# A change to a kernel

A Trainium2 kernel in Tile for eight cores. Each change is traced through the code before it is run; then its result is given, and at the end why.

## The inputs

From the reference program:

~~~python
kernel_name = 'mk_conv_attn_hybrid_d2_conv_nhwc96_b0d37e'
~~~

The reference program's inputs, by name, type and shape, before any split over the cores:

~~~text
x: bfloat16 [4, 64, 64, 96]
L0_conv_ln_gamma: bfloat16 [96]
L0_conv_ln_beta: bfloat16 [96]
L0_conv_W_in: bfloat16 [96, 4896]
L0_conv_b_in: bfloat16 [4896]
L0_conv_W_out: bfloat16 [96, 96]
L0_conv_b_out: bfloat16 [96]
L1_attn_Wqkv: bfloat16 [96, 288]
L1_attn_bqkv: bfloat16 [288]
L1_attn_Wff: bfloat16 [96, 96]
L1_attn_bff: bfloat16 [96]
L1_ffn_W1: bfloat16 [384, 96]
L1_ffn_b1: bfloat16 [384]
L1_ffn_W2: bfloat16 [96, 384]
L1_ffn_b2: bfloat16 [96]
~~~

## The kernel

This version passes the check below.

~~~python
import numpy as np
import ml_dtypes
import concourse.bass as bass
from concourse import mybir
from concourse.libnrt import get_dma_mask_from_physical, logical_to_physical_core_id
from concourse.libnrt import PhysicalAddress
BF = mybir.dt.bfloat16
F32 = mybir.dt.float32
F16 = mybir.dt.float16
U16 = mybir.dt.uint16
AL = mybir.AluOpType
AF = mybir.ActivationFunctionType
ET = mybir.EngineType
LNEXP = "natural_log_exp_and_others"
NU = 24
C = 96
H = 48
T = 4096
CH = 512
NCH = T // CH
NG = 4
GRP = 512
MAGIC = float(3 * 2 ** 30)
def input_shard_spec():
    return {"x": (("core_a", "core_b"), None, None, None)}
def _tables():
    bf = np.zeros((128, 128 + 144 + 96 + 96 + 64 + 96 + 64 * 12), np.float32)
    off = {}
    pos = 0
    def put(name, arr):
        nonlocal pos
        off[name] = (pos, arr.shape[0], arr.shape[1])
        bf[: arr.shape[0], pos:pos + arr.shape[1]] = arr
        pos += arr.shape[1]
    put("ident", np.eye(128, dtype=np.float32))
    ind = np.zeros((128, 144), np.float32)
    for cg in range(3):
        for p in range(128):
            ind[p, cg * 48 + cg * 16 + p // 8] = 1.0
    put("ind", ind)
    j = -1.0 / 96.0
    jhi = float(np.float32(j).astype(ml_dtypes.bfloat16))
    put("jhi", np.full((96, 96), jhi, np.float32))
    put("jlo", np.full((96, 96), j - jhi, np.float32))
    oh = np.zeros((96, 64), np.float32)
    for k in range(8):
        oh[:, k * 8 + k] = 1.0
    put("oh", oh)
    hm = np.zeros((96, 96), np.float32)
    for h in range(6):
        hm[h * 16:(h + 1) * 16, h * 16:(h + 1) * 16] = 0.25
    put("hm", hm)
    sel = np.zeros((8, 8 * 96), np.float32)
    for k in range(8):
        sel[k, k * 96:(k + 1) * 96] = 1.0
    put("sel", sel)
    f = np.zeros((96, 288), np.float32)
    f[:, 0:96] = np.eye(96) - 1.0 / 96.0
    for c in range(96):
        g = c // 3
        f[g * 3:(g + 1) * 3, 96 + c] = 1.0 / 3.0
    f[:, 192:288] = np.eye(96)
    return bf.astype(ml_dtypes.bfloat16), off, f
def kernel(tc, ins, outs):
    nc = tc.nc
    out = outs[0]
    x = ins["x"]
    tab, off, ftab = _tables()
    tab_d = nc.inline_tensor(tab, name="tab_bf")
    ftab_d = nc.inline_tensor(ftab, name="tab_f32")
    one_d = (nc.inline_tensor(np.ones((1, T), ml_dtypes.bfloat16), name="one_bf"),
             nc.inline_tensor(np.ones((1, T), np.float16), name="one_hf"))
    W_in, b_in = ins["L0_conv_W_in"], ins["L0_conv_b_in"]
    with (
        tc.sbuf_pool(name="const", bufs=1) as cp,
        tc.sbuf_pool(name="work", bufs=2) as wp,
    ):
        yo = cp.tile([H, NG * GRP], BF, name="yo")
        s1o = cp.tile([C, C], BF, name="s1o")
        gath = cp.tile([128, 8, NG, 384], BF, name="gath")
        with tc.collective(
            replica_groups=[list(range(8))],
            shared_outs=[yo[:], s1o[:], gath[:]],
            sems=6 + NG,
        ) as cc, tc.manual_schedule():
            body(nc, tc, cc, ins, out, x, tab, off, tab_d, ftab_d, one_d, W_in, b_in,
                 cp, wp, yo, s1o, gath)
def peer(arm, rank):
    logical = arm.logical - arm.logical % 8 + rank
    phys = logical_to_physical_core_id(logical, arm.node_id_4)
    pa = PhysicalAddress.from_phys(phys, node_id=arm.node_id_4)
    return pa, get_dma_mask_from_physical(arm.pa.phys, phys)
def body(nc, tc, cc, ins, out, x, tab, off, tab_d, ftab_d, one_d, W_in, b_in,
         cp, wp, yo, s1o, gath):
    nc.scalar.preload_act_table_set(LNEXP)
    tabs = cp.tile([128, tab.shape[1]], BF, name="tabs")
    nc.sync.dma_start(out=tabs[:, 0:128], in_=tab_d[:, 0:128])
    xt = cp.tile([128, 8, 4, C], BF, name="xt")
    xv = x.rearrange("b h w c -> (b h w) c").rearrange("(m p j) c -> p m j c", p=128, j=4)
    for i, eng in enumerate((nc.scalar, nc.sync, nc.scalar, nc.sync)):
        eng.dma_start(out=xt[:, 2 * i:2 * i + 2], in_=xv[:, 2 * i:2 * i + 2])
    nc.scalar.dma_start(out=tabs[:, 128:], in_=tab_d[:, 128:])
    ftabs = cp.tile([C, 288], F32, name="ftabs")
    nc.gpsimd.dma_start(out=ftabs[:], in_=ftab_d[:, :])
    def K(name):
        o, r, n = off[name]
        return tabs[0:r, o:o + n]
    ident = K("ident")
    i96 = ident[0:C, 0:C]
    hb_sp = nc.sync.partition_id() % 2
    hb_pe = nc.tensor.partition_id() % 2
    NW = 3 * H + 3 * 768
    W = cp.tile([C + 1, NW], BF, name="W")
    b_in2 = b_in.rearrange("(o n) -> o n", o=1)
    big_in = W_in[:, 3 * C:].rearrange("c (k n) -> c k n", k=3)
    big_b = b_in2[:, 3 * C:].rearrange("c (k n) -> c k n", k=3)
    for base, dst in ((2 * C, 0), (0, H)):
        nc.sync.dma_start(out=W[0:C, dst:dst + H], in_=W_in[:, bass.ds(hb_sp * H + base, H)])
        nc.sync.dma_start(out=W[C:C + 1, dst:dst + H], in_=b_in2[:, bass.ds(hb_sp * H + base, H)])
    Wv = W[:, 3 * H:].rearrange("c (k n) -> c k n", k=3)
    nc.sync.dma_start(out=Wv[0:C], in_=big_in[:, :, bass.ds(hb_sp * 768, 768)])
    nc.sync.dma_start(out=Wv[C:C + 1], in_=big_b[:, :, bass.ds(hb_sp * 768, 768)])
    nc.sync.dma_start(out=W[0:C, 2 * H:3 * H], in_=W_in[:, bass.ds(hb_sp * H + C, H)])
    nc.sync.dma_start(out=W[C:C + 1, 2 * H:3 * H], in_=b_in2[:, bass.ds(hb_sp * H + C, H)])
    AO, BO, CO = 3 * H, 3 * H + 768, 3 * H + 1536
    xT = cp.tile([C + 1, T], BF, name="xT")
    xn = cp.tile([C + 1, T], F16, name="xn")
    ua = cp.tile([C + 1, NG * GRP], BF, name="ua")
    nc.gpsimd.dma_start(out=xT[C:C + 1, :], in_=one_d[0][:, :])
    nc.gpsimd.dma_start(out=xn[C:C + 1, :], in_=one_d[1][:, :])
    gam8 = cp.tile([8, C], BF, name="gam8")
    nc.gpsimd.dma_start(out=gam8[:], in_=ins["L0_conv_ln_gamma"].rearrange("(o n) -> o n", o=1).to_broadcast([8, C]))
    betab = cp.tile([C, 1], BF, name="betab")
    nc.gpsimd.dma_start(out=betab[:], in_=ins["L0_conv_ln_beta"].rearrange("(n o) -> n o", o=1))
    w1 = cp.tile([128, 3, C], BF, name="w1")
    nc.gpsimd.dma_start(out=w1[:], in_=ins["L1_ffn_W1"].rearrange("(b p) c -> p b c", p=128))
    w2 = cp.tile([C, 384], BF, name="w2")
    nc.gpsimd.dma_start(out=w2[:], in_=ins["L1_ffn_W2"][:, :])
    b1 = cp.tile([128, 3, 1], BF, name="b1")
    nc.gpsimd.dma_start(out=b1[:], in_=ins["L1_ffn_b1"].rearrange("(b p o) -> p b o", p=128, o=1))
    b2 = cp.tile([128, C], BF, name="b2")
    nc.gpsimd.dma_start(out=b2[:], in_=ins["L1_ffn_b2"].rearrange("(o n) -> o n", o=1).to_broadcast([128, C]))
    Ib = cp.tile([C + 1, C], BF, name="Ib")
    nc.gpsimd.dma_start(out=Ib[0:C, :], in_=tab_d[0:C, 0:C])
    nc.gpsimd.dma_start(out=Ib[C:C + 1, :], in_=ins["L0_conv_b_out"].rearrange("(o n) -> o n", o=1))
    Wqkv = cp.tile([C + 1, 288], BF, name="Wqkv")
    nc.gpsimd.dma_start(out=Wqkv[0:C, :], in_=ins["L1_attn_Wqkv"][:, :])
    nc.gpsimd.dma_start(out=Wqkv[C:C + 1, :], in_=ins["L1_attn_bqkv"].rearrange("(o n) -> o n", o=1))
    Wff = cp.tile([C, C], BF, name="Wff")
    nc.gpsimd.dma_start(out=Wff[:], in_=ins["L1_attn_Wff"][:, :])
    bff = cp.tile([1, C], BF, name="bff")
    nc.gpsimd.dma_start(out=bff[:], in_=ins["L1_attn_bff"].rearrange("(o n) -> o n", o=1))
    nc.gpsimd.dma_start(out=ua[C:C + 1, :], in_=one_d[0][:, 0:NG * GRP])
    Wo = cp.tile([H, 2, C], BF, name="Wo")
    nc.sync.dma_start(out=Wo[:, 0, :], in_=ins["L0_conv_W_out"][bass.ds(hb_sp * H, H), :])
    nc.sync.dma_start(out=Wo[:, 1, :], in_=ins["L0_conv_W_out"][bass.ds(H - hb_sp * H, H), :])
    eps = cp.tile([128, 2], F32, name="eps")
    nc.vector.memset(eps[:, 0:1], 1e-5)
    nc.vector.memset(eps[:, 1:2], 1e-3)
    ones = cp.tile([128, 512], BF, name="ones")
    nc.vector.memset(ones[:], 1.0)
    onef = cp.tile([1, C], F32, name="onef")
    nc.vector.memset(onef[:], 1.0)
    du = cp.tile([C, T + 1], F16, name="du")
    nc.vector.memset(du[:, 0:1], 0.0)
    gd = cp.tile([H, T], F16, name="gd")
    ysb = cp.tile([H, 2, NG * GRP], BF, name="ysb")
    tsb = cp.tile([C, NG * GRP], BF, name="tsb")
    M = cp.tile([C + 1, C], BF, name="M")
    W1T = cp.tile([C, 3, 128], F16, name="W1T")
    W2T = cp.tile([128, 3, C], F16, name="W2T")
    b1f = cp.tile([128, 3], F32, name="b1f")
    b2h = cp.tile([128, C], F16, name="b2h")
    WqT = cp.tile([C, C + 1], BF, name="WqT")
    s1 = cp.tile([C, C], BF, name="s1")
    n1 = cp.tile([C, C], BF, name="n1")
    e97 = cp.tile([1, C + 1], BF, name="e97")
    nc.vector.memset(e97[:], 0.0)
    nc.vector.memset(e97[:, C:C + 1], 1.0)
    def q_mul(ap16):
        u = ap16.bitcast(U16)
        nc.vector.tensor_scalar(u, u, MAGIC, MAGIC, AL.add, AL.subtract)
    def norm(src, dst, n, alloc, between):
        hold = {}
        def one():
            zc = alloc([C, n], "zc")
            nc.tensor.matmul(zc[:], i96, src, start=True, stop=False)
            nc.tensor.matmul(zc[:], K("jhi"), src, start=False, stop=False)
            nc.tensor.matmul(zc[:], K("jlo"), src, start=False, stop=True)
            hold["sq"] = sq = wp.tile([C, n], BF, name="sq2")
            nc.scalar.activation(sq[:], zc[:], AF.Square)
            hold["zs"] = zs = wp.tile([C, n], BF, name="zs")
            nc.vector.tensor_copy(zs[:], zc[:])
        def two():
            vs = alloc([1, n], "vv")
            nc.tensor.matmul(vs[:], ones[0:C, 0:1], hold["sq"][:], start=True, stop=True)
            lv = wp.tile([1, n], F32, name="lv2", bufs=1)
            nc.scalar.activation(lv[:], vs[:], AF.Ln, bias=eps[0:1, 0:1], scale=1.0 / 96.0)
            hold["rf"] = rf = wp.tile([1, n], F16, name="rf2")
            nc.scalar.activation(rf[:], lv[:], AF.Exp, scale=-0.5)
        def three():
            rb = alloc([C, n], "rb")
            nc.tensor.matmul(rb[:], oneh[0:1, 0:C], hold["rf"][:], start=True, stop=True)
            nc.vector.tensor_tensor(dst, hold["zs"][:], rb[:], AL.mult)
        return one, two, three
    oneh = cp.tile([1, C], F16, name="oneh")
    nc.vector.memset(oneh[:], 1.0)
    with (
        tc.psum_pool(name="psb", bufs=2) as psb,
        tc.psum_pool(name="psm", bufs=1) as psm,
    ):
        scan_phase(**{k: v for k, v in locals().items()})
    with tc.psum_pool(name="pst", bufs=1) as pst:
        tail_phase(**{k: v for k, v in locals().items() if k not in ("psb", "psm")})
def scan_phase(nc, tc, cc, ins, cp, wp, psb, psm, yo, s1o, xt, K, ident, i96, hb_pe, W, AO, BO, CO,
               gam8, betab, Wo, Ib, Wqkv, Wff, bff, w1, w2, b1, b2, eps, ones, xT, xn, ua, du, gd, ysb, tsb,
               M, W1T, W2T, b1f, b2h, WqT, s1, n1, e97, q_mul, norm, ftabs, **_):
    def big(shape, dt, name):
        return psb.tile(shape, dt, name=name, tag="big")
    def misc(shape, name, dt=F32):
        return psm.tile(shape, dt, name=name, tag="misc", bufs=2)
    def warm(n):
        p = misc([128, CH], "warm")
        for _ in range(n):
            nc.tensor.matmul(p[:], ones[:, 0:128], ones[:], start=True, stop=True)
    warm(7)
    bst = cp.tile([C, 8, 6], F32, name="bst")
    for m in range(8):
        tp = big([C, 4, 128], BF, "tp") if m % 2 else misc([C, 4, 128], "tp", BF)
        for j in range(4):
            nc.tensor.transpose(tp[:, j, :], xt[:, m, j, :], ident)
        nc.vector.bn_stats(bst[:, m, :], tp[:].rearrange("c j p -> c (j p)"))
        nc.scalar.copy(xT[0:C, m * CH:(m + 1) * CH].rearrange("c (p j) -> c j p", j=4), tp[:])
    warm(8)
    st = cp.tile([C, 8], F32, name="st")
    nc.vector.bn_aggr(st[:, 0:2], bst[:].rearrange("c a b -> c (a b)"))
    nc.vector.scalar_tensor_tensor(st[:, 1:2], st[:, 0:1], st[:, 0:1], st[:, 1:2], AL.mult, AL.add)
    gs = misc([C, 2], "gs")
    nc.tensor.matmul(gs[:], ftabs[:, 96:192], st[:, 0:2], start=True, stop=True)
    nc.vector.tensor_copy(st[:, 2:4], gs[:])
    nc.vector.scalar_tensor_tensor(st[:, 4:5], st[:, 2:3], st[:, 2:3], st[:, 3:4], AL.mult, AL.subtract)
    nc.scalar.activation(st[:, 5:6], st[:, 4:5], AF.Ln, bias=eps[0:C, 0:1], scale=-1.0)
    nc.scalar.activation(st[:, 6:7], st[:, 5:6], AF.Exp, scale=-0.5)
    W1 = cp.tile([C + 1, C], F16, name="Wcen")
    nc.vector.scalar_tensor_tensor(st[:, 7:8], st[:, 2:3], -1.0, st[:, 6:7], AL.mult, AL.mult)
    nc.vector.tensor_scalar(W1[0:C, :], ftabs[:, 0:96], st[:, 6:7], None, AL.mult)
    po = misc([1, C], "po")
    nc.tensor.matmul(po[:], st[:, 7:8], ftabs[:, 0:96], start=True, stop=True)
    nc.vector.tensor_copy(W1[C:C + 1, :], po[:])
    selg = cp.tile([8, 8, C], F16, name="selg")
    nc.gpsimd.tensor_tensor(selg[:], K("sel").rearrange("p (a b) -> p a b", a=8),
                            gam8[:, None, :].to_broadcast([8, 8, C]), AL.mult)
    betaf = cp.tile([C, 1], F32, name="betaf")
    nc.gpsimd.tensor_copy(betaf[:], betab[:])
    oh = K("oh").rearrange("p (a b) -> p a b", a=8)
    vs = psm.tile([8, CH], F32, name="vs", tag="kv", bufs=1)
    for i in range(4):
        zp = big([C, 2, CH], F32, "zp")
        for j in range(2):
            m = 2 * i + j
            nc.tensor.matmul(zp[:, j, :], W1[:], xT[:, m * CH:(m + 1) * CH], start=True, stop=True)
        sq = wp.tile([C, 2, CH], BF, name="sq")
        nc.scalar.activation(sq[:], zp[:], AF.Square)
        nc.vector.tensor_copy(xn[0:C, 2 * i * CH:2 * (i + 1) * CH].rearrange("c (a b) -> c a b", a=2), zp[:])
        for j in range(2):
            m = 2 * i + j
            nc.tensor.matmul(vs[:], oh[:, m, :], sq[:, j, :], start=(m == 0), stop=(m == 7))
    warm(6)
    lv = wp.tile([8, CH], F32, name="lv", bufs=1)
    nc.scalar.activation(lv[:], vs[:], AF.Ln, bias=eps[0:8, 1:2], scale=1.0 / 96.0)
    rf = wp.tile([8, CH], F16, name="rf", bufs=1)
    nc.scalar.activation(rf[:], lv[:], AF.Exp, scale=-0.5)
    w1h = cp.tile([128, 3, C], F16, name="w1h")
    w1b = cp.tile([128, 3, C], BF, name="w1b")
    w2h = cp.tile([C, 384], F16, name="w2h")
    w2b = cp.tile([C, 384], BF, name="w2b")
    b1h = cp.tile([128, 3], F16, name="b1h")
    for h_, o_ in ((w1h[:], w1[:]), (w2h[:], w2[:]), (b1h[:], b1[:, :, 0]), (b2h[:], b2[:])):
        nc.vector.tensor_copy(h_, o_)
    for h_ in (w1h, w2h, b1h, b2h):
        q_mul(h_[:])
    nc.vector.tensor_copy(w1b[:], w1h[:])
    nc.vector.tensor_copy(w2b[:], w2h[:])
    nc.vector.tensor_copy(b1f[:], b1h[:])
    def weights(b):
        tp = misc([C, 128], "tw1", BF)
        nc.tensor.transpose(tp[:], w1b[:, b, :], ident)
        nc.scalar.copy(W1T[:, b, :], tp[:])
        tp2 = misc([128, C], "tw2", BF)
        nc.tensor.transpose(tp2[:], w2b[:, b * 128:(b + 1) * 128], i96)
        nc.scalar.copy(W2T[:, b, :], tp2[:])
    def wq():
        tq = misc([C, C + 1], "tq", BF)
        nc.tensor.transpose(tq[:], Wqkv[:, 0:C], ident[0:C + 1, 0:C + 1])
        nc.scalar.copy(WqT[:], tq[:])
    def scale(m):
        sl = slice(m * CH, (m + 1) * CH)
        rb = misc([C, CH], "rb")
        nc.tensor.matmul(rb[:], selg[:, m, :], rf[:], start=True, stop=True)
        nc.vector.tensor_tensor(xn[0:C, sl], xn[0:C, sl], rb[:], AL.mult)
        eng = nc.vector if m == 0 else nc.gpsimd
        eng.tensor_scalar(xn[0:C, sl], xn[0:C, sl], 1.0, betaf[:], AL.mult, AL.add)
    def delta(m):
        sl = slice(m * CH, (m + 1) * CH)
        dup = misc([C, CH], "dup")
        nc.tensor.matmul(dup[:], W[:, 0:C], xn[:, sl], start=True, stop=True)
        nc.scalar.copy(du[:, m * CH + 1:(m + 1) * CH + 1], dup[:])
    def gate(m):
        sl = slice(m * CH, (m + 1) * CH)
        gp = misc([H, CH], "gp")
        nc.tensor.matmul(gp[:], W[:, C:C + H], xn[:, sl], start=True, stop=True)
        gsb = wp.tile([H, CH], F16, name="gsb")
        nc.scalar.activation(gsb[:], gp[:], AF.Sigmoid)
        nc.vector.tensor_tensor(gd[:, sl], gsb[:], du[0:H, m * CH + 1:(m + 1) * CH + 1], AL.mult)
    rows = {}
    def spread(m):
        c0 = m * CH
        dbc = wp.tile([128, 3, CH], F16, name="dbc")
        ubc = wp.tile([128, 3, CH], F16, name="ubc")
        for cg in range(3):
            nc.sync.dma_start(out=dbc[:, cg, :],
                              in_=du[cg * 16:(cg + 1) * 16, c0:c0 + CH].rearrange("(a o) t -> a o t", o=1).to_broadcast([16, 8, CH]))
            nc.sync.dma_start(out=ubc[:, cg, :],
                              in_=du[H + cg * 16:H + (cg + 1) * 16, c0 + 1:c0 + 1 + CH].rearrange("(a o) t -> a o t", o=1).to_broadcast([16, 8, CH]))
        rows[m] = dbc, ubc
    ind = K("ind").rearrange("p (a b) -> p a b", a=3)
    xTv = xT[:].rearrange("c (k h w) -> c k h w", h=2, w=256)
    a_s, b_s, c_s, ap_, bp_, g_, cg_, yp_ = ({} for _ in range(8))
    def proj(k):
        m, cg = divmod(k, 3)
        c0 = m * CH
        for base, name, dst, bufs in ((AO, "pa", a_s, 3), (BO, "pb", b_s, 3), (CO, "pc", c_s, 4)):
            p = big([128, 2, CH], F32, name)
            for sh in range(2):
                o = base + cg * 256 + sh
                nc.tensor.matmul(p[:, sh, :], W[:, o:o + 255:2], xn[:, c0:c0 + CH], start=True, stop=True)
            dst[k] = wp.tile([128, 2, CH], F16, name=name + "s", bufs=bufs)
            nc.scalar.copy(dst[k][:], p[:])
    def mul_a(k):
        m, cg = divmod(k, 3)
        ap_[k] = wp.tile([128, 2, CH], F16, name="ap_")
        nc.vector.tensor_tensor(ap_[k][:], a_s.pop(k)[:], rows[m][0][:, cg:cg + 1, :].to_broadcast([128, 2, CH]), AL.mult)
    def mul_b(k):
        m, cg = divmod(k, 3)
        bp_[k] = wp.tile([128, 2, CH], F16, name="bp_", bufs=3)
        nc.gpsimd.tensor_tensor(bp_[k][:], b_s.pop(k)[:], rows[m][1][:, cg:cg + 1, :].to_broadcast([128, 2, CH]), AL.mult)
    def scan(k, sh):
        if sh == 0:
            g_[k] = wp.tile([128, 2, CH], BF, name="g%d" % (k % 3))
        init = 0.0 if k < 3 else g_[k - 3][:, sh, CH - 1:CH]
        nc.vector.tensor_tensor_scan(g_[k][:, sh, :], ap_[k][:, sh, :], bp_[k][:, sh, :], init, AL.mult, AL.add)
    def mul_c(k):
        cg_[k] = wp.tile([128, 2, CH], BF, name="cgp", bufs=3)
        eng = nc.vector if k % 3 == 0 else nc.gpsimd
        eng.tensor_tensor(cg_[k][:], c_s.pop(k)[:], g_[k][:], AL.mult)
    def total(k):
        m, cg = divmod(k, 3)
        if cg == 0:
            yp_[m] = psm.tile([H, CH], F32, name="yp", tag="y", bufs=1)
        for sh in range(2):
            nc.tensor.matmul(yp_[m][:], ind[:, cg, :], cg_[k][:, sh, :],
                             start=(cg == 0 and sh == 0), stop=(cg == 2 and sh == 1))
    def finish(m):
        c0 = m * CH
        nc.vector.tensor_tensor(ysb[:, :, m * 256:(m + 1) * 256],
                                yp_[m][:].rearrange("c (h w) -> c h w", h=2),
                                gd[:, c0:c0 + CH].rearrange("c (h w) -> c h w", h=2), AL.mult)
    def send(idx, k0, k1):
        cs = slice(k0 * 256, k1 * 256)
        for arm in tc.SwitchCoreId([ET.Pool], n=128):
            r = arm.logical % 8
            pa, mask = peer(arm, r ^ 1)
            cc.remote_dma(yo[:, cs], ysb[:, 1 - r % 2, cs], remote_sem=cc.sems[idx],
                          pid=pa.pnc, routing_id=pa.rid, dma_engine_mask=mask)
    def arrive(idx, k0, k1):
        cs = slice(k0 * 256, k1 * 256)
        cc.wait_inc(cc.sems[idx], 16, acquire=[yo[:, cs]])
    kvp = [None]
    def post(k0, k1):
        n = (k1 - k0) * 256
        cs = slice(k0 * 256, k1 * 256)
        nt = n // 128
        hold = {}
        def first():
            tp = misc([C, n], "tps")
            nc.tensor.matmul(tp[:], Ib[:], xTv[:, k0:k1, bass.ds(hb_pe, 1), :], start=True, stop=False)
            nc.tensor.matmul(tp[:], Wo[:, 0, :], ysb[:, bass.ds(hb_pe, 1), cs], start=False, stop=False)
            nc.tensor.matmul(tp[:], Wo[:, 1, :], yo[:, cs], start=False, stop=True)
            nc.scalar.copy(tsb[:, cs], tp[:])
        def kv():
            kvs = hold["kvs"] = wp.tile([128, 4, 192], BF, name="kvs")
            for q in range(nt // 2):
                kvt = misc([128, 384], "kvt")
                for s in range(2):
                    o = k0 * 256 + (2 * q + s) * 128
                    nc.tensor.matmul(kvt[:, s * 192:(s + 1) * 192], ua[:, o:o + 128], Wqkv[:, C:3 * C],
                                     start=True, stop=True)
                nc.scalar.copy(kvs[:, 2 * q:2 * q + 2, :], kvt[:].rearrange("p (s e) -> p s e", s=2))
        def outer():
            if kvp[0] is None:
                kvp[0] = psm.tile([C, C], F32, name="kvp", tag="kv", bufs=1)
            kvs = hold["kvs"]
            for s in range(nt):
                nc.tensor.matmul(kvp[0][:], kvs[:, s, 96:192], kvs[:, s, 0:96],
                                 start=(k0 == 0 and s == 0), stop=(k1 == 8 and s == nt - 1))
        return [first, *norm(tsb[:, cs], ua[0:C, cs], n, misc, None), kv, outer]
    jobs = {}
    def at(slot, fn, *args):
        jobs.setdefault(slot, []).append((fn, args))
    for m in range(2, 8):
        at(m - 2, scale, m)
    for m in range(2, 8):
        at(m - 1, delta, m)
        at(3 * m - 3, spread, m)
    for m in range(8):
        at(m, gate, m)
    for b in range(3):
        at(8 + b, weights, b)
    at(11, wq)
    at(7, nc.scalar.preload_act_table_set, LNEXP)
    plan = [(0, 0, 2, 8), (1, 2, 4, 14), (2, 4, 6, 20), (3, 6, 7, 23), (4, 7, 8, 25)]
    for idx, k0, k1, s0 in plan:
        at(s0, send, idx, k0, k1)
        at(s0 + 1, arrive, idx, k0, k1)
        for i, fn in enumerate(post(k0, k1)):
            at(s0 + 2 + i, fn)
    scale(0)
    delta(0)
    spread(0)
    scale(1)
    delta(1)
    proj(0)
    proj(1)
    spread(1)
    mul_b(0)
    mul_a(0)
    last = max(jobs)
    for k in range(last + 1):
        if 0 <= k - 2 < NU:
            total(k - 2)
        if k + 2 < NU:
            proj(k + 2)
        if k < NU:
            scan(k, 0)
        if k + 1 < NU:
            mul_b(k + 1)
            mul_a(k + 1)
        if k < NU:
            scan(k, 1)
        if 0 <= k - 1 < NU:
            mul_c(k - 1)
        if 0 <= k - 2 < NU and (k - 2) % 3 == 2:
            finish((k - 2) // 3)
        for fn, args in jobs.get(k, ()):
            fn(*args)
    nc.vector.tensor_tensor(s1[:], kvp[0][:], K("hm"), AL.mult)
    for arm in tc.SwitchCoreId([ET.Pool], n=128):
        pa, mask = peer(arm, (arm.logical % 8) ^ 1)
        cc.remote_dma(s1o[:], s1[:], remote_sem=cc.sems[5], pid=pa.pnc, routing_id=pa.rid, dma_engine_mask=mask)
    cc.wait_inc(cc.sems[5], 16, acquire=[s1o[:]])
    n1p = misc([C, C], "n1p")
    nc.tensor.matmul(n1p[:], s1[:], Wff[:], start=True, stop=False)
    nc.tensor.matmul(n1p[:], s1o[:], Wff[:], start=False, stop=True)
    nc.vector.tensor_copy(n1[:], n1p[:])
    mp = misc([C + 1, C], "mp")
    nc.tensor.matmul(mp[:], WqT[:], n1[:], start=True, stop=False)
    nc.tensor.matmul(mp[:], e97[:], bff[:], start=False, stop=True)
    nc.vector.tensor_copy(M[:], mp[:])
def tail_phase(nc, tc, cc, out, cp, wp, pst, gath, i96, tsb, ua, M, W1T, W2T, b1f, b2h, q_mul, norm, **_):
    ov = out.rearrange("b h w c -> b (h w c)").rearrange("b (k h q e) -> b k h q e", k=8, h=2, q=64)
    def alloc(shape, name):
        return pst.tile(shape, F32, name=name)
    def group(grp):
        gs_ = slice(grp * GRP, (grp + 1) * GRP)
        t2 = wp.tile([C, GRP], BF, name="t2", bufs=4)
        xq = wp.tile([C, GRP], F16, name="xq")
        hold = {}
        def start():
            t2p = alloc([C, GRP], "t2p")
            nc.tensor.matmul(t2p[:], i96, tsb[:, gs_], start=True, stop=False)
            nc.tensor.matmul(t2p[:], M[:], ua[:, gs_], start=False, stop=True)
            nc.scalar.copy(t2[:], t2p[:])
        one, two, three = norm(t2[:], xq[:], GRP, alloc, None)
        def quant():
            three()
            q_mul(xq[:])
        def hidden():
            h1 = wp.tile([128, 3, GRP], F16, name="h1", bufs=1)
            h2 = hold["h2"] = wp.tile([128, 3, GRP], F16, name="h2")
            for b in range(3):
                hp = pst.tile([128, GRP], F32, name="hp", bufs=2)
                nc.tensor.matmul(hp[:], W1T[:, b, :], xq[:], start=True, stop=True)
                nc.scalar.copy(h1[:, b, :], hp[:])
                nc.vector.tensor_scalar(h2[:, b, :], h1[:, b, :], b1f[:, b:b + 1], 0.0, AL.add, AL.max)
            q_mul(h2[:])
        def final():
            h2 = hold["h2"]
            yq = alloc([128, 4, C], "yq")
            for j in range(4):
                for b in range(3):
                    nc.tensor.matmul(yq[:, j, :], h2[:, b, j:GRP:4], W2T[:, b, :], start=(b == 0), stop=(b == 2))
            y1 = wp.tile([128, 4, C], F16, name="y1")
            nc.scalar.copy(y1[:], yq[:])
            rs = alloc([128, 4, C], "rs")
            for j in range(4):
                nc.tensor.matmul(rs[:, j, :], t2[:, j:GRP:4], i96, start=True, stop=True)
            y2 = wp.tile([128, 4, C], F16, name="y2")
            nc.vector.tensor_tensor(y2[:], y1[:], b2h[:, None, :].to_broadcast([128, 4, C]), AL.add)
            fin = hold["fin"] = wp.tile([128, 384], BF, name="fin", bufs=4)
            nc.vector.tensor_tensor(fin[:].rearrange("p (a b) -> p a b", a=4), rs[:], y2[:], AL.add)
        def ship():
            fin = hold["fin"]
            sem = cc.sems[6 + grp]
            for arm in tc.SwitchCoreId([ET.Pool, ET.SP], n=128):
                r = arm.logical % 8
                if r == 0:
                    cnt = 0
                    for s in range(1, 8):
                        ps = logical_to_physical_core_id(arm.logical + s, arm.node_id_4)
                        cnt += bin(get_dma_mask_from_physical(ps, arm.pa.phys)).count("1")
                    cc.wait_inc(sem, cnt, acquire=[gath[:]])
                    for s in range(8):
                        src = fin[:] if s == 0 else gath[:, s, grp, :]
                        for kk in range(2):
                            nc.sync.dma_start(out=ov[s // 2, 2 * grp + kk, s % 2],
                                              in_=src[kk * 64:(kk + 1) * 64, :])
                else:
                    pa, mask = peer(arm, 0)
                    cc.remote_dma(gath[:, r, grp, :], fin[:], remote_sem=sem,
                                  pid=pa.pnc, routing_id=pa.rid, dma_engine_mask=mask)
        return [start, one, two, quant, hidden, final, ship]
    stages = [group(grp) for grp in range(NG)]
    for step in range(NG + 6):
        for grp in range(NG):
            if 0 <= step - grp < 7:
                stages[grp][step - grp]()
~~~

## The check

Each version is built for the chip and then run in the instruction-level simulator with its race detector on. The run must end, and the outputs must be finite and agree with the reference within bounds. A version can fail by a data race, a semaphore race, a deadlock, NaN or inf, wrong values, a read of memory that it has not written, or a refusal by the build. The simulator fills memory that was never written with NaN and refuses most reads of bytes that still belong to an earlier tile. Tile gives a tile its slot at its first write; tiles of one tag take their slots in the order in which the code first writes them, while other ready work may be reordered; a deadlock over slots is found when the kernel is built. The race detector takes semaphore waits and drains, with what follows from them, as order. Queue order serves between TensorE's matmuls and transposes, except in the row-tile case below; on another engine it does not order a compute instruction's write after an earlier compute instruction's read, whatever the distance. It also counts as data races, when nothing orders them, two engines on one PSUM bank and 32-partition quadrant, reads included; two matmuls from different row tiles of one tiling mode into one bank and quadrant; and two Pool instructions in which different Q7 cores both read or both write the same 16 partitions, the cores being counted from each operand's start partition. A wait on an engine's compute instruction covers its earlier compute instructions. Most reads of SBUF or PSUM bytes last written under another tensor's name are refused, padding included.

## Change 1, to the kernel above

~~~diff
--- before.py
+++ after.py
@@ -110,7 +110,8 @@
     hb_sp = nc.sync.partition_id() % 2
     hb_pe = nc.tensor.partition_id() % 2
     NW = 3 * H + 3 * 768
-    W = cp.tile([C + 1, NW], BF, name="W")
+    W = cp.tile([128, NW], BF, name="W")
+    nc.vector.memset(W[C:128, :], 0.0)
     b_in2 = b_in.rearrange("(o n) -> o n", o=1)
     big_in = W_in[:, 3 * C:].rearrange("c (k n) -> c k n", k=3)
     big_b = b_in2[:, 3 * C:].rearrange("c (k n) -> c k n", k=3)
@@ -123,11 +124,11 @@
     nc.sync.dma_start(out=W[0:C, 2 * H:3 * H], in_=W_in[:, bass.ds(hb_sp * H + C, H)])
     nc.sync.dma_start(out=W[C:C + 1, 2 * H:3 * H], in_=b_in2[:, bass.ds(hb_sp * H + C, H)])
     AO, BO, CO = 3 * H, 3 * H + 768, 3 * H + 1536
-    xT = cp.tile([C + 1, T], BF, name="xT")
-    xn = cp.tile([C + 1, T], F16, name="xn")
-    ua = cp.tile([C + 1, NG * GRP], BF, name="ua")
-    nc.gpsimd.dma_start(out=xT[C:C + 1, :], in_=one_d[0][:, :])
-    nc.gpsimd.dma_start(out=xn[C:C + 1, :], in_=one_d[1][:, :])
+    xT = cp.tile([128, T], BF, name="xT")
+    xn = cp.tile([128, T], F16, name="xn")
+    nc.vector.memset(xT[C:128, :], 1.0)
+    nc.vector.memset(xn[C:128, :], 1.0)
+    ua = cp.tile([128, NG * GRP], BF, name="ua")
     gam8 = cp.tile([8, C], BF, name="gam8")
     nc.gpsimd.dma_start(out=gam8[:], in_=ins["L0_conv_ln_gamma"].rearrange("(o n) -> o n", o=1).to_broadcast([8, C]))
     betab = cp.tile([C, 1], BF, name="betab")
@@ -140,17 +141,19 @@
     nc.gpsimd.dma_start(out=b1[:], in_=ins["L1_ffn_b1"].rearrange("(b p o) -> p b o", p=128, o=1))
     b2 = cp.tile([128, C], BF, name="b2")
     nc.gpsimd.dma_start(out=b2[:], in_=ins["L1_ffn_b2"].rearrange("(o n) -> o n", o=1).to_broadcast([128, C]))
-    Ib = cp.tile([C + 1, C], BF, name="Ib")
+    Ib = cp.tile([128, C], BF, name="Ib")
+    nc.vector.memset(Ib[C:128, :], 0.0)
     nc.gpsimd.dma_start(out=Ib[0:C, :], in_=tab_d[0:C, 0:C])
     nc.gpsimd.dma_start(out=Ib[C:C + 1, :], in_=ins["L0_conv_b_out"].rearrange("(o n) -> o n", o=1))
-    Wqkv = cp.tile([C + 1, 288], BF, name="Wqkv")
+    Wqkv = cp.tile([128, 288], BF, name="Wqkv")
+    nc.vector.memset(Wqkv[C:128, :], 0.0)
     nc.gpsimd.dma_start(out=Wqkv[0:C, :], in_=ins["L1_attn_Wqkv"][:, :])
     nc.gpsimd.dma_start(out=Wqkv[C:C + 1, :], in_=ins["L1_attn_bqkv"].rearrange("(o n) -> o n", o=1))
     Wff = cp.tile([C, C], BF, name="Wff")
     nc.gpsimd.dma_start(out=Wff[:], in_=ins["L1_attn_Wff"][:, :])
     bff = cp.tile([1, C], BF, name="bff")
     nc.gpsimd.dma_start(out=bff[:], in_=ins["L1_attn_bff"].rearrange("(o n) -> o n", o=1))
-    nc.gpsimd.dma_start(out=ua[C:C + 1, :], in_=one_d[0][:, 0:NG * GRP])
+    nc.vector.memset(ua[C:128, :], 1.0)
     Wo = cp.tile([H, 2, C], BF, name="Wo")
     nc.sync.dma_start(out=Wo[:, 0, :], in_=ins["L0_conv_W_out"][bass.ds(hb_sp * H, H), :])
     nc.sync.dma_start(out=Wo[:, 1, :], in_=ins["L0_conv_W_out"][bass.ds(H - hb_sp * H, H), :])
@@ -166,7 +169,8 @@
     gd = cp.tile([H, T], F16, name="gd")
     ysb = cp.tile([H, 2, NG * GRP], BF, name="ysb")
     tsb = cp.tile([C, NG * GRP], BF, name="tsb")
-    M = cp.tile([C + 1, C], BF, name="M")
+    M = cp.tile([128, C], BF, name="M")
+    nc.vector.memset(M[C:128, :], 0.0)
     W1T = cp.tile([C, 3, 128], F16, name="W1T")
     W2T = cp.tile([128, 3, C], F16, name="W2T")
     b1f = cp.tile([128, 3], F32, name="b1f")
@@ -184,9 +188,8 @@
         hold = {}
         def one():
             zc = alloc([C, n], "zc")
-            nc.tensor.matmul(zc[:], i96, src, start=True, stop=False)
-            nc.tensor.matmul(zc[:], K("jhi"), src, start=False, stop=False)
-            nc.tensor.matmul(zc[:], K("jlo"), src, start=False, stop=True)
+            nc.tensor.matmul(zc[:], P16[:], src, start=True, stop=True)
+            yield
             hold["sq"] = sq = wp.tile([C, n], BF, name="sq2")
             nc.scalar.activation(sq[:], zc[:], AF.Square)
             hold["zs"] = zs = wp.tile([C, n], BF, name="zs")
@@ -194,6 +197,7 @@
         def two():
             vs = alloc([1, n], "vv")
             nc.tensor.matmul(vs[:], ones[0:C, 0:1], hold["sq"][:], start=True, stop=True)
+            yield
             lv = wp.tile([1, n], F32, name="lv2", bufs=1)
             nc.scalar.activation(lv[:], vs[:], AF.Ln, bias=eps[0:1, 0:1], scale=1.0 / 96.0)
             hold["rf"] = rf = wp.tile([1, n], F16, name="rf2")
@@ -201,8 +205,11 @@
         def three():
             rb = alloc([C, n], "rb")
             nc.tensor.matmul(rb[:], oneh[0:1, 0:C], hold["rf"][:], start=True, stop=True)
+            yield
             nc.vector.tensor_tensor(dst, hold["zs"][:], rb[:], AL.mult)
         return one, two, three
+    P16 = cp.tile([C, C], F16, name="P16")
+    nc.vector.tensor_copy(P16[:], ftabs[:, 0:96])
     oneh = cp.tile([1, C], F16, name="oneh")
     nc.vector.memset(oneh[:], 1.0)
     with (
@@ -241,7 +248,8 @@
     nc.vector.scalar_tensor_tensor(st[:, 4:5], st[:, 2:3], st[:, 2:3], st[:, 3:4], AL.mult, AL.subtract)
     nc.scalar.activation(st[:, 5:6], st[:, 4:5], AF.Ln, bias=eps[0:C, 0:1], scale=-1.0)
     nc.scalar.activation(st[:, 6:7], st[:, 5:6], AF.Exp, scale=-0.5)
-    W1 = cp.tile([C + 1, C], F16, name="Wcen")
+    W1 = cp.tile([128, C], F16, name="Wcen")
+    nc.vector.memset(W1[C:128, :], 0.0)
     nc.vector.scalar_tensor_tensor(st[:, 7:8], st[:, 2:3], -1.0, st[:, 6:7], AL.mult, AL.mult)
     nc.vector.tensor_scalar(W1[0:C, :], ftabs[:, 0:96], st[:, 6:7], None, AL.mult)
     po = misc([1, C], "po")
@@ -254,6 +262,11 @@
     nc.gpsimd.tensor_copy(betaf[:], betab[:])
     oh = K("oh").rearrange("p (a b) -> p a b", a=8)
     vs = psm.tile([8, CH], F32, name="vs", tag="kv", bufs=1)
+    sqs = []
+    def square_sum(i):
+        for j in range(2):
+            m = 2 * i + j
+            nc.tensor.matmul(vs[:], oh[:, m, :], sqs[i][:, j, :], start=(m == 0), stop=(m == 7))
     for i in range(4):
         zp = big([C, 2, CH], F32, "zp")
         for j in range(2):
@@ -262,10 +275,12 @@
         sq = wp.tile([C, 2, CH], BF, name="sq")
         nc.scalar.activation(sq[:], zp[:], AF.Square)
         nc.vector.tensor_copy(xn[0:C, 2 * i * CH:2 * (i + 1) * CH].rearrange("c (a b) -> c a b", a=2), zp[:])
-        for j in range(2):
-            m = 2 * i + j
-            nc.tensor.matmul(vs[:], oh[:, m, :], sq[:, j, :], start=(m == 0), stop=(m == 7))
-    warm(6)
+        sqs.append(sq)
+        if i:
+            square_sum(i - 1)
+    warm(2)
+    square_sum(3)
+    warm(5)
     lv = wp.tile([8, CH], F32, name="lv", bufs=1)
     nc.scalar.activation(lv[:], vs[:], AF.Ln, bias=eps[0:8, 1:2], scale=1.0 / 96.0)
     rf = wp.tile([8, CH], F16, name="rf", bufs=1)
@@ -285,35 +300,47 @@
     def weights(b):
         tp = misc([C, 128], "tw1", BF)
         nc.tensor.transpose(tp[:], w1b[:, b, :], ident)
-        nc.scalar.copy(W1T[:, b, :], tp[:])
         tp2 = misc([128, C], "tw2", BF)
         nc.tensor.transpose(tp2[:], w2b[:, b * 128:(b + 1) * 128], i96)
+        yield
+        nc.scalar.copy(W1T[:, b, :], tp[:])
         nc.scalar.copy(W2T[:, b, :], tp2[:])
     def wq():
         tq = misc([C, C + 1], "tq", BF)
-        nc.tensor.transpose(tq[:], Wqkv[:, 0:C], ident[0:C + 1, 0:C + 1])
+        nc.tensor.transpose(tq[:], Wqkv[0:C + 1, 0:C], ident[0:C + 1, 0:C + 1])
+        yield
         nc.scalar.copy(WqT[:], tq[:])
     def scale(m):
         sl = slice(m * CH, (m + 1) * CH)
         rb = misc([C, CH], "rb")
         nc.tensor.matmul(rb[:], selg[:, m, :], rf[:], start=True, stop=True)
+        yield
         nc.vector.tensor_tensor(xn[0:C, sl], xn[0:C, sl], rb[:], AL.mult)
-        eng = nc.vector if m == 0 else nc.gpsimd
+    def shift(m):
+        yield
+        sl = slice(m * CH, (m + 1) * CH)
+        eng = nc.vector if m < 2 else nc.gpsimd
         eng.tensor_scalar(xn[0:C, sl], xn[0:C, sl], 1.0, betaf[:], AL.mult, AL.add)
     def delta(m):
         sl = slice(m * CH, (m + 1) * CH)
         dup = misc([C, CH], "dup")
         nc.tensor.matmul(dup[:], W[:, 0:C], xn[:, sl], start=True, stop=True)
+        yield
         nc.scalar.copy(du[:, m * CH + 1:(m + 1) * CH + 1], dup[:])
     def gate(m):
         sl = slice(m * CH, (m + 1) * CH)
         gp = misc([H, CH], "gp")
         nc.tensor.matmul(gp[:], W[:, C:C + H], xn[:, sl], start=True, stop=True)
-        gsb = wp.tile([H, CH], F16, name="gsb")
-        nc.scalar.activation(gsb[:], gp[:], AF.Sigmoid)
-        nc.vector.tensor_tensor(gd[:, sl], gsb[:], du[0:H, m * CH + 1:(m + 1) * CH + 1], AL.mult)
-    rows = {}
+        yield
+        gsb[m] = wp.tile([H, CH], F16, name="gsb")
+        nc.scalar.activation(gsb[m][:], gp[:], AF.Sigmoid)
+    def gate_mul(m):
+        yield
+        sl = slice(m * CH, (m + 1) * CH)
+        nc.vector.tensor_tensor(gd[:, sl], gsb[m][:], du[0:H, m * CH + 1:(m + 1) * CH + 1], AL.mult)
+    rows, gsb = {}, {}
     def spread(m):
+        yield
         c0 = m * CH
         dbc = wp.tile([128, 3, CH], F16, name="dbc")
         ubc = wp.tile([128, 3, CH], F16, name="ubc")
@@ -326,10 +353,11 @@
     ind = K("ind").rearrange("p (a b) -> p a b", a=3)
     xTv = xT[:].rearrange("c (k h w) -> c k h w", h=2, w=256)
     a_s, b_s, c_s, ap_, bp_, g_, cg_, yp_ = ({} for _ in range(8))
-    def proj(k):
+    groups = ((AO, "pa", a_s, 3), (BO, "pb", b_s, 3), (CO, "pc", c_s, 4))
+    def proj(k, which):
         m, cg = divmod(k, 3)
         c0 = m * CH
-        for base, name, dst, bufs in ((AO, "pa", a_s, 3), (BO, "pb", b_s, 3), (CO, "pc", c_s, 4)):
+        for base, name, dst, bufs in groups[which]:
             p = big([128, 2, CH], F32, name)
             for sh in range(2):
                 o = base + cg * 256 + sh
@@ -366,6 +394,7 @@
                                 yp_[m][:].rearrange("c (h w) -> c h w", h=2),
                                 gd[:, c0:c0 + CH].rearrange("c (h w) -> c h w", h=2), AL.mult)
     def send(idx, k0, k1):
+        yield
         cs = slice(k0 * 256, k1 * 256)
         for arm in tc.SwitchCoreId([ET.Pool], n=128):
             r = arm.logical % 8
@@ -373,6 +402,7 @@
             cc.remote_dma(yo[:, cs], ysb[:, 1 - r % 2, cs], remote_sem=cc.sems[idx],
                           pid=pa.pnc, routing_id=pa.rid, dma_engine_mask=mask)
     def arrive(idx, k0, k1):
+        yield
         cs = slice(k0 * 256, k1 * 256)
         cc.wait_inc(cc.sems[idx], 16, acquire=[yo[:, cs]])
     kvp = [None]
@@ -386,16 +416,20 @@
             nc.tensor.matmul(tp[:], Ib[:], xTv[:, k0:k1, bass.ds(hb_pe, 1), :], start=True, stop=False)
             nc.tensor.matmul(tp[:], Wo[:, 0, :], ysb[:, bass.ds(hb_pe, 1), cs], start=False, stop=False)
             nc.tensor.matmul(tp[:], Wo[:, 1, :], yo[:, cs], start=False, stop=True)
+            yield
             nc.scalar.copy(tsb[:, cs], tp[:])
         def kv():
             kvs = hold["kvs"] = wp.tile([128, 4, 192], BF, name="kvs")
+            kvt = []
             for q in range(nt // 2):
-                kvt = misc([128, 384], "kvt")
+                kvt.append(misc([128, 384], "kvt"))
                 for s in range(2):
                     o = k0 * 256 + (2 * q + s) * 128
-                    nc.tensor.matmul(kvt[:, s * 192:(s + 1) * 192], ua[:, o:o + 128], Wqkv[:, C:3 * C],
+                    nc.tensor.matmul(kvt[q][:, s * 192:(s + 1) * 192], ua[:, o:o + 128], Wqkv[:, C:3 * C],
                                      start=True, stop=True)
-                nc.scalar.copy(kvs[:, 2 * q:2 * q + 2, :], kvt[:].rearrange("p (s e) -> p s e", s=2))
+            yield
+            for q in range(nt // 2):
+                nc.scalar.copy(kvs[:, 2 * q:2 * q + 2, :], kvt[q][:].rearrange("p (s e) -> p s e", s=2))
         def outer():
             if kvp[0] is None:
                 kvp[0] = psm.tile([C, C], F32, name="kvp", tag="kv", bufs=1)
@@ -403,43 +437,66 @@
             for s in range(nt):
                 nc.tensor.matmul(kvp[0][:], kvs[:, s, 96:192], kvs[:, s, 0:96],
                                  start=(k0 == 0 and s == 0), stop=(k1 == 8 and s == nt - 1))
+            yield
         return [first, *norm(tsb[:, cs], ua[0:C, cs], n, misc, None), kv, outer]
     jobs = {}
     def at(slot, fn, *args):
         jobs.setdefault(slot, []).append((fn, args))
+    def table():
+        yield
+        nc.scalar.preload_act_table_set(LNEXP)
     for m in range(2, 8):
         at(m - 2, scale, m)
-    for m in range(2, 8):
-        at(m - 1, delta, m)
+        at(m - 1, shift, m)
+        at(m, delta, m)
         at(3 * m - 3, spread, m)
     for m in range(8):
-        at(m, gate, m)
+        s = m if m < 2 else 7 + m // 2
+        at(s, gate, m)
+        at(s + 1, gate_mul, m)
+    at(12, table)
     for b in range(3):
-        at(8 + b, weights, b)
-    at(11, wq)
-    at(7, nc.scalar.preload_act_table_set, LNEXP)
-    plan = [(0, 0, 2, 8), (1, 2, 4, 14), (2, 4, 6, 20), (3, 6, 7, 23), (4, 7, 8, 25)]
+        at(14 + b, weights, b)
+    at(17, wq)
+    plan = [(0, 0, 2, 9), (1, 2, 4, 14), (2, 4, 6, 20), (3, 6, 7, 23), (4, 7, 8, 25)]
     for idx, k0, k1, s0 in plan:
         at(s0, send, idx, k0, k1)
         at(s0 + 1, arrive, idx, k0, k1)
         for i, fn in enumerate(post(k0, k1)):
             at(s0 + 2 + i, fn)
-    scale(0)
-    delta(0)
-    spread(0)
-    scale(1)
-    delta(1)
-    proj(0)
-    proj(1)
-    spread(1)
+    def run(fn, *args):
+        for _ in fn(*args):
+            pass
+    run(scale, 0)
+    run(shift, 0)
+    run(delta, 0)
+    run(spread, 0)
+    proj(0, slice(0, 3))
+    run(scale, 1)
+    run(shift, 1)
+    run(delta, 1)
+    proj(1, slice(0, 3))
+    run(spread, 1)
     mul_b(0)
     mul_a(0)
     last = max(jobs)
+    NEED = {"weights": 2, "kv": 2}
+    NEED.update(dict.fromkeys(("shift", "gate_mul", "spread", "send", "arrive", "outer", "table"), 0))
     for k in range(last + 1):
+        if k + 2 < NU:
+            proj(k + 2, slice(0, 1))
         if 0 <= k - 2 < NU:
             total(k - 2)
+        now = []
+        for fn, args in jobs.get(k, ()):
+            need = NEED.get(fn.__name__, 1)
+            while now and sum(n for _, n in now) + need > 2:
+                next(now.pop(0)[0], None)
+            job = fn(*args)
+            next(job, None)
+            now.append((job, need))
         if k + 2 < NU:
-            proj(k + 2)
+            proj(k + 2, slice(1, 3))
         if k < NU:
             scan(k, 0)
         if k + 1 < NU:
@@ -451,8 +508,8 @@
             mul_c(k - 1)
         if 0 <= k - 2 < NU and (k - 2) % 3 == 2:
             finish((k - 2) // 3)
-        for fn, args in jobs.get(k, ()):
-            fn(*args)
+        for job, _ in now:
+            next(job, None)
     nc.vector.tensor_tensor(s1[:], kvp[0][:], K("hm"), AL.mult)
     for arm in tc.SwitchCoreId([ET.Pool], n=128):
         pa, mask = peer(arm, (arm.logical % 8) ^ 1)
@@ -465,7 +522,7 @@
     mp = misc([C + 1, C], "mp")
     nc.tensor.matmul(mp[:], WqT[:], n1[:], start=True, stop=False)
     nc.tensor.matmul(mp[:], e97[:], bff[:], start=False, stop=True)
-    nc.vector.tensor_copy(M[:], mp[:])
+    nc.vector.tensor_copy(M[0:C + 1, :], mp[:])
 def tail_phase(nc, tc, cc, out, cp, wp, pst, gath, i96, tsb, ua, M, W1T, W2T, b1f, b2h, q_mul, norm, **_):
     ov = out.rearrange("b h w c -> b (h w c)").rearrange("b (k h q e) -> b k h q e", k=8, h=2, q=64)
     def alloc(shape, name):
@@ -479,10 +536,11 @@
             t2p = alloc([C, GRP], "t2p")
             nc.tensor.matmul(t2p[:], i96, tsb[:, gs_], start=True, stop=False)
             nc.tensor.matmul(t2p[:], M[:], ua[:, gs_], start=False, stop=True)
+            yield
             nc.scalar.copy(t2[:], t2p[:])
         one, two, three = norm(t2[:], xq[:], GRP, alloc, None)
         def quant():
-            three()
+            yield from three()
             q_mul(xq[:])
         def hidden():
             h1 = wp.tile([128, 3, GRP], F16, name="h1", bufs=1)
@@ -493,6 +551,7 @@
                 nc.scalar.copy(h1[:, b, :], hp[:])
                 nc.vector.tensor_scalar(h2[:, b, :], h1[:, b, :], b1f[:, b:b + 1], 0.0, AL.add, AL.max)
             q_mul(h2[:])
+            yield
         def final():
             h2 = hold["h2"]
             yq = alloc([128, 4, C], "yq")
@@ -506,8 +565,9 @@
                 nc.tensor.matmul(rs[:, j, :], t2[:, j:GRP:4], i96, start=True, stop=True)
             y2 = wp.tile([128, 4, C], F16, name="y2")
             nc.vector.tensor_tensor(y2[:], y1[:], b2h[:, None, :].to_broadcast([128, 4, C]), AL.add)
-            fin = hold["fin"] = wp.tile([128, 384], BF, name="fin", bufs=4)
-            nc.vector.tensor_tensor(fin[:].rearrange("p (a b) -> p a b", a=4), rs[:], y2[:], AL.add)
+            fin = hold["fin"] = gath[:, 0, grp, :]
+            nc.vector.tensor_tensor(fin.rearrange("p (a b) -> p a b", a=4), rs[:], y2[:], AL.add)
+            yield
         def ship():
             fin = hold["fin"]
             sem = cc.sems[6 + grp]
@@ -519,18 +579,19 @@
                         ps = logical_to_physical_core_id(arm.logical + s, arm.node_id_4)
                         cnt += bin(get_dma_mask_from_physical(ps, arm.pa.phys)).count("1")
                     cc.wait_inc(sem, cnt, acquire=[gath[:]])
-                    for s in range(8):
-                        src = fin[:] if s == 0 else gath[:, s, grp, :]
-                        for kk in range(2):
-                            nc.sync.dma_start(out=ov[s // 2, 2 * grp + kk, s % 2],
-                                              in_=src[kk * 64:(kk + 1) * 64, :])
+                    for kk in range(2):
+                        for h in range(2):
+                            nc.sync.dma_start(out=ov[:, 2 * grp + kk, h].rearrange("b q e -> q b e"),
+                                              in_=gath[kk * 64:(kk + 1) * 64, h:8:2, grp, :])
                 else:
                     pa, mask = peer(arm, 0)
-                    cc.remote_dma(gath[:, r, grp, :], fin[:], remote_sem=sem,
+                    cc.remote_dma(gath[:, r, grp, :], fin, remote_sem=sem,
                                   pid=pa.pnc, routing_id=pa.rid, dma_engine_mask=mask)
+            yield
         return [start, one, two, quant, hidden, final, ship]
     stages = [group(grp) for grp in range(NG)]
     for step in range(NG + 6):
         for grp in range(NG):
             if 0 <= step - grp < 7:
-                stages[grp][step - grp]()
+                for _ in stages[grp][step - grp]():
+                    pass
~~~

### Trace

1. The hunks, in order.
 - `W`, `xT`, `xn`, `ua`, `Ib`, `Wqkv`, `M`, `Wcen` grow from 97 to 128 partitions. A Vector memset fills partitions 96–127, with 0.0 for the weights and 1.0 for `xT`, `xn`, `ua`. The three ones DMAs go.
 - `norm`: three matmuls become one with `P16`, and each stage becomes a generator.
 - `square_sum` lags one trip, and warm counts change.
 - Jobs are split by `yield`, with `shift`, `gate_mul` and `table` new and `proj` taking a slice.
 - Slots move: gates to 0, 1, 8–10, table to 12, weights to 14–16, wq to 17, plan 0 to 9.
 - The loop starts jobs before the second part of `proj`, under a `NEED` budget of 2.
 - `M[0:C + 1, :]` is copied. `fin` becomes `gath[:, 0, grp, :]`, and core 0 ships with 4 DMAs per group.

2. Are all rows of the 128-row operands written before the matmuls? `W[C:128, :]` is zeroed over all 2448 columns, then rows 0–95 and 96 come by DMA; the column ranges 0–47, 48–95, 96–143 and 144–2447 cover everything. `xn[C:128, :]` and `xT[C:128, :]` are 1.0 over all 4096 columns, so row 96 is still the ones row and rows 97–127 contribute 0 × 1. `Ib`, `Wqkv` and `Wcen` have the same zeros below row 96. The memset precedes the row-96 write in each, and Tile orders that overlap. Start 96 with 32 partitions stays within one quadrant. Closed.

3. `M`: `nc.vector.memset(M[C:128, :], 0.0)` comes first, then the copy of `mp` (97 rows) into `M[0:C + 1, :]`. `ua` has ones in rows 96–127, and rows 0–95 are written by `three` for every column before the tail. `wq` reads `Wqkv[0:C + 1, 0:C]`, matching the 97-row identity. Shapes agree.

4. `P16` is the fp16 form of I − 1/96, symmetric, so the transposed-stationary rule does not matter. Its moving operand is bf16, the mix `W1` with `xT` already uses. Is accuracy enough? 0.989583 rounds to 2027/2048 = 0.989746, an error of 1.6e-4. Most of it is a common factor that cancels in the normalization, and the rest is below bf16 rounding at 2^-9. It may flip a few rounding decisions in `q_mul`, as any rounding change can. `P16` is written after the definition of `norm` but before either phase calls it. Closed.

5. `square_sum`, with `sq` in 2 slots. i=0 writes sq0. i=1 writes sq1, then reads sq0. i=2 takes sq0's slot after that read, then reads sq1. i=3 takes sq1's slot, then reads sq2. After `warm(2)`, sq3 is read with m=6, 7, and stop falls on m=7. `start` is m=0 only. The `Ln` read of `vs` follows. No slot cycle.

6. Can more than two `misc` tiles be open? The loop pops and finishes the oldest jobs while the sum plus need exceeds 2.
 - Slot 0: scale(2), gate(0), total 2.
 - Slot 3: spread(2), delta(3), shift(4), scale(5), total 2.
 - Slot 9: spread(4), gate_mul(2), gate_mul(3), gate(4), gate(5), send of plan 0, total 2.
 - Slot 15: spread(6), weights(1) need 2, kv of plan 0 need 2; spread and weights are finished first.
 - Slot 16: weights(2), outer, first of plan 1; weights is finished first.
 - Slot 26: kv of plan 2 is finished before `one` of plan 3. Slot 29 is alike.
 `kv` allocates 2 tiles for n=512 and 1 for n=256; `weights` allocates 2. `outer` uses the `kv` tag, whose `vs` was read before the loop. A third tile's first write therefore always follows the reads that free a slot.

7. Does a first half read something produced too late?
 - xn: scale(m) at m−2, shift(m) in the second half of m−1, delta(m) in the first half of m. `proj(6)` (m=2) runs at k=4 and `proj(21)` (m=7) at k=19. In time.
 - du: delta(2) ends slot 2 and spread(2) is slot 3; delta(7) ends slot 7 and spread(7) is slot 18. mul_b(6) at k=5 finds `rows[2]`.
 - spread(6), finished early at slot 15, reuses m=4's slot, last read by the multiplies of k=14, issued at iteration 13.
 - gd: `finish(2)` is at k=10 and gate_mul(2) at 9; finish(3) at 13, finish(0) at 4 with gate_mul(0) at 1. gate_mul(6) and (7) are at 11, finish(6) at 22.
 - gsb: in slot 9 gate_mul(2), (3) precede the new writes of gate(4), (5) in the list, so two slots suffice.
 Every chain closes; delta, gate_mul(2), the gsb slots and the post stages are among those that close exactly.

8. Post chain. Plan 0 sends at 9, after finish(1) at k=7; arrive 10, first 11, one 12, two 13, three 14, kv 15, outer 16. Each stage's second half ends before the next slot's first half. Plan 4 sends at 25: `send` yields first, so its body runs after `finish(7)` in iteration 25. Last outer is 32, with stop there, and `s1` reads after. Semaphore indices and the 16 counts are untouched. Sigmoids end in slot 10, before the table preload at 12 and the first `Ln` at 13.

9. `proj(k, slice)`: list slices 0:1 and 1:3 cover all three groups once. In iteration k, `pc` for k+2 is written while k−1, k, k+1 are unread: 4 tiles, bufs 4. `pa` and `pb` hold two or fewer live. `total(k-2)` reads a `cgp` made in iteration k−1. `yp` of m starts at k=3m+2 after finish(m−1) at 3m+1.

10. PSUM space and conflicts: `big` 2×2 banks, `misc` 2, `y` 1, `kv` 1, total 8, unchanged. SBUF gains 192 bytes for `P16` and loses the `fin` slots. The accumulations into `tps` and `t2p` change K from 97 to 128 for one member only; every operand starts at partition 0, so no new row-tile offset appears.

11. `fin` inside `gath`: is slot 0 free of remote writers? Peers write `gath[:, r, grp, :]` with r from 1 to 7 and only on core 0, so slot 0 is local on every core. On the peers the remote DMA reads it after the Vector write, and no later group writes the same `grp`. On core 0, `acquire=[gath[:]]` covers the slot as well, but final(g) precedes ship(g), and final(g+1) follows ship(g) in code, so any overlap Tile sees only adds order; the peers' sends do not wait on core 0's final. No cycle. How the acquire of a locally written range is booked is not printed.

12. Output DMAs: `ov[:, 2 * grp + kk, h]` is [4, 64, 384], rearranged to [64, 4, 384]. The source `gath[kk*64:(kk+1)*64, h:8:2, grp, :]` is [64, 4, 384] with s = 2b + h, the old `ov[s // 2, ..., s % 2]`. Partitions come from dim 0 and later steps stay in the row, as the Trainium skill's DMA rules require. Its strided span skips other groups' bytes, so remote writes for grp+1 do not touch the bytes read. The wait for all seven peers still precedes it.

13. Generators in the tail are exhausted by `for _ in`; `quant` uses `yield from three()`, and `hidden`, `final` and `ship` end with a yield. Nothing is skipped.

14. No fault was found. The riskiest new access is the local write into the shared `gath[:, 0, grp, :]`, closed by the remote destinations `gath[:, r, grp, :]` with r ≠ 0 and by the program order of `final` before `ship`. What remains is the booking of the acquire and a small numeric shift. The forecast is a pass.

Verdict before the run: it passes the check (chance of passing: 77 in 100).

### Result

The version passed the check.

## Why change 1 passed

A near version deadlocked:

~~~text
concourse.bass_interp.DeadlockException: Deadlock detected!
Tile tps_933 (needed by I-934, InstMatmult from kernel.py::416) is waiting for a slot of tag 'misc' of pool 'psm' (bufs=2); all of that tag's slots are held by tw1_929, tw2_931.
Tile dbc_1268 (needed by I-1270, InstDMACopy from kernel.py::348) is waiting for a slot of tag 'dbc' (without tag= or offset=, a tile's tag is its name) of pool 'work' (bufs=2); all of that tag's slots are held by dbc_1029, dbc_911.
If the tiles on a line above must be live at the same time, raise bufs= for their tag or give some of them another tag.
[cut]
~~~

From that version to this one (the hunks that bear on the fault; one other is left out):

~~~diff
--- before.py
+++ after.py
@@ -452,11 +452,12 @@
         at(3 * m - 3, spread, m)
     for m in range(8):
-        at(m, gate, m)
-        at(m + 1, gate_mul, m)
-    at(8, table)
+        s = m if m < 2 else 7 + m // 2
+        at(s, gate, m)
+        at(s + 1, gate_mul, m)
+    at(12, table)
     for b in range(3):
-        at(9 + b, weights, b)
-    at(12, wq)
-    plan = [(0, 0, 2, 8), (1, 2, 4, 14), (2, 4, 6, 20), (3, 6, 7, 23), (4, 7, 8, 25)]
+        at(14 + b, weights, b)
+    at(17, wq)
+    plan = [(0, 0, 2, 9), (1, 2, 4, 14), (2, 4, 6, 20), (3, 6, 7, 23), (4, 7, 8, 25)]
     for idx, k0, k1, s0 in plan:
         at(s0, send, idx, k0, k1)
@@ -480,4 +481,6 @@
     mul_a(0)
     last = max(jobs)
+    NEED = {"weights": 2, "kv": 2}
+    NEED.update(dict.fromkeys(("shift", "gate_mul", "spread", "send", "arrive", "outer", "table"), 0))
     for k in range(last + 1):
         if k + 2 < NU:
@@ -485,7 +488,12 @@
         if 0 <= k - 2 < NU:
             total(k - 2)
-        now = [fn(*args) for fn, args in jobs.get(k, ())]
-        for job in now:
+        now = []
+        for fn, args in jobs.get(k, ()):
+            need = NEED.get(fn.__name__, 1)
+            while now and sum(n for _, n in now) + need > 2:
+                next(now.pop(0)[0], None)
+            job = fn(*args)
             next(job, None)
+            now.append((job, need))
         if k + 2 < NU:
             proj(k + 2, slice(1, 3))
@@ -501,5 +509,5 @@
         if 0 <= k - 2 < NU and (k - 2) % 3 == 2:
             finish((k - 2) // 3)
-        for job in now:
+        for job, _ in now:
             next(job, None)
     nc.vector.tensor_tensor(s1[:], kvp[0][:], K("hm"), AL.mult)
~~~

The easiest place to break was the two-slot `misc` tag (`bufs=2`). Jobs now write their PSUM tiles in a first half and, unless the budget finishes them sooner, read them only after `proj(k + 2, slice(1, 3))`, so tiles of several jobs stand open together. Tiles of one tag are first written in code order; a third tile written before the first one's reader can close a cycle. For readers on ScalarE it does so through that `proj`: they stand in the code behind its copies, and its matmuls stand behind the third tile's matmul on TensorE.

The near version started every job of a slot at once: `now = [fn(*args) for fn, args in jobs.get(k, ())]`, then one `next(job, None)` each. With `at(9 + b, weights, b)` and plan 0 at 8, slot 10 held `weights(1)` and `first`. `weights` writes `tw1` and `tw2` before its `yield`; `first` then needs `tps`. The message says this: `tps_933` waits, with the slots held by `tw1_929` and `tw2_931`, whose `nc.scalar.copy` came later in code. The `dbc` line is likely a consequence.

Here `while now and sum(n for _, n in now) + need > 2: next(now.pop(0)[0], None)` emits the oldest readers first, and `NEED` charges `weights` and `kv` 2, every other job that takes a `misc` tile 1. The new slots alone would not suffice: slot 16 still holds `weights(2)` and `first` of plan 1.

On a chip. No chip run of this version is shown, and a pass in the simulator leaves that open.

The trace in hindsight. The forecast was right. Step 6 decided it: the budget line finishes the oldest job before a third `misc` tile is written, and slot 16 is the same meeting of `weights` and `first` that deadlocked the near version.

Its short remark "Slot 29 is alike" holds too: slot 29 has `kv` of plan 3 and then `two` of plan 4, and `kv`, charged 2, is finished first.

Step 11 left open how the acquire of a locally written range is booked. The announcement itself holds no engine; core 0's later reads and writes of `gath` wait for the count, so `final` of the next group is merely delayed, and the pass agrees. Step 4's numeric doubt is settled too.

To carry over. When jobs are split so that PSUM tiles are written in one half and read in a later one, count per slot the tiles of each tag open at once against `bufs`, in code order, including jobs that open two.
